# A change to a kernel

A Trainium2 kernel in raw Bass. Each change is traced through the code before it is run; then its result is given, and at the end why.

## The kernel

This version passes the check below. Parts that the changes do not touch are left out, as marked.

~~~python
from contextlib import ExitStack
import concourse.bass as bass
from concourse import mybir
F32 = mybir.dt.float32
F32R = mybir.dt.float32r
I32 = mybir.dt.int32
BF16 = mybir.dt.bfloat16
ALU = mybir.AluOpType
ACT = mybir.ActivationFunctionType
AX = mybir.AxisListType
P = 128
D = 256
KT = D // P
H, HD = 16, 16
WIN = 64
GT = 256
TPG = GT // P
BPG = GT // WIN
HPT = P // HD
QH = HPT // 2
E = 8
# ... lines 22 to 24 left out
K = 2
ZR = D + 2
def expert_tiles(T):
    return -(-((K * T + E * (P - 1)) // P) // 8) * 8
# ... lines 29 to 35 stand in the diff
def layer(nc, x, wqkvo, wgate, bias, wffn, identity, consts, out):
    T = x.shape[0]
    NT = T // P
    NG = T // GT
    GPB = 1024 // GT
    XC = 8
    NS = wffn.shape[1] - E
    NTS = expert_tiles(T)
    REGION = T + P
    GA = 5
    NU = 3
    NW = E + NS
    at, NCONST = constants(T)
    with ExitStack() as ctx:
        def sb(name, shape, dt=F32):
            return ctx.enter_context(nc.sbuf_tensor(name, shape, dt))
        def sem(name):
            return ctx.enter_context(nc.semaphore(name))
        def f(ap):
            return ap.bitcast(F32)
# ... lines 56 to 59 left out
        wF = [sb(f"wF{a}", [P, E + NS, 6 * P], F32R) for a in range(2)]
# ... lines 61 to 64 left out
        probs = sb("probs", [P, 2, KT * HPT * WIN])
# ... lines 66 to 83 left out
        identf = sb("identf", [P, P])
# ... lines 85 to 87 left out
        onesf = sb("onesf", [P, P])
        logits = sb("logits", [P, NT, E])
# ... lines 90 to 92 left out
        before = sb("before", [P, P], BF16)
# ... lines 94 to 100 left out
        picked = sb("picked", [P, K + 1, TPG, E])
        slots = sb("slots", [P, TPG, E])
        slot = sb("slot", [P, GPB, K, TPG], I32)
        fill = sb("fill", [P, ZR])
        fill_at = sb("fill_at", [P, E], I32)
        counts = sb("counts", [P, 4, E])
# ... lines 107 to 113 stand in the diff
        ps = ctx.enter_context(nc.psum_tensor("ps", [P, 8, 512], F32))
        S = [ps[:, 2 * i:2 * i + 2, :] for i in range(2)]
        yo = vm[:, :, :, :, :].rearrange("p a t h d -> p (a t h d)").rearrange("p (b c) -> p b c", b=8)
        vtflat = vt[:, :, :, :, :].rearrange("p a t h d -> p (a t h d)")
        hf = vtflat[:, 0:NU * GT].rearrange("p (a c) -> p a c", a=NU)
        sg = vtflat[:, NU * GT:2 * NU * GT].rearrange("p (a c) -> p a c", a=NU)
        h1 = vtflat[:, 1536:1536 + 4 * P].rearrange("p (a b c) -> p a b c", a=2, b=2)
        ya = [flat[:, c:c + K * TPG * D].rearrange("p (t j d) -> p j t d", j=K, t=TPG) for flat, n in (
            (bd[:, :, :, :, :, :].rearrange("p a m n h q -> p (a m n h q)"), 4),
            (z[:, :, :, :].rearrange("p g t c -> p (g t c)"), 2), (wraw, 2))
# ... lines 124 to 130 stand in the diff
        few = probs[:, 1, 704:704 + E * NT].rearrange("p (e k) -> p e k", e=E)
        def const(name):
            return cst[:, at[name][0]:at[name][0] + at[name][1]]
# ... lines 134 to 137 left out
        zt_order = [g % 2 for g in range(GA)] + [(g - GA) % 5 for g in range(GA, NG)]
        zt_of = [(zt_places[n], s_zt[n], 16 * (zt_order[:g].count(n) + 1)) for g, n in enumerate(zt_order)]
        PV, RT, BANK_A, BANK_B = 4, 5, 6, 7
# ... lines 141 to 171 left out
        s_pv, s_pvc, s_pvT = sem("pv_in_psum"), sem("pv_copied"), sem("pv_by_queries")
        s_rc, s_o, s_oTp = sem("reciprocals"), sem("o_ready"), sem("oT_in_psum")
        s_oTh, s_oTl = sem("oT_hi"), sem("oT_lo")
        s_wo, s_x2 = sem("attention_out_in_psum"), sem("x2_ready")
        s_zTp, s_zTh, s_zTl = sem("zT_in_psum"), sem("zT_hi"), sem("zT_lo")
        s_lgp, s_lg = sem("logits_in_psum"), sem("logits_ready")
        s_zst = sem("zT_stored")
        s_tok = sem("tokens_numbered")
# ... lines 180 to 185 stand in the diff
        s_T, s_zh, s_zl = sem("rows_transposed"), sem("rows_hi"), sem("rows_lo")
        s_g1, s_s1, s_h1 = sem("tile_gate_up"), sem("tile_silu"), sem("tile_hidden")
        s_hT, s_hTh, s_hTl = sem("hidden_transposed"), sem("hiddenT_hi"), sem("hiddenT_lo")
        s_d1, s_y1, s_ds = sem("tile_out"), sem("tile_scaled"), sem("tile_places")
        s_ya = [sem(f"expert_rows_{i}") for i in range(NY)]
        s_yy, s_cb = sem("expert_rows_together"), sem("expert_rows_added")
        s_wG = sem("router_weights_split")
        s_esc = sem("router_scores")
# ... lines 194 to 200 stand in the diff
        zT_dram = nc.dram_tensor("zT_scratch", (NG, P, 2 * KT * GT), F32, kind="Internal").ap()
        def wait_apart(eng, s, value):
# ... lines 203 to 206 left out
        def after(eng, s, value):
            if not isinstance(value, int) or value > 0:
                eng.wait_ge(s, value)
# ... lines 210 to 216 left out
        def sweep_tiles(eng, tile, begin=None):
# ... lines 218 to 224 left out
        def later(q, m, d):
            return 8 * q + m + d, q + (m + d) // 8, (m + d) % 8
        XPC = NT // XC
        with nc.Block() as block:
            @block.sync
            def _(eng):
# ... lines 231 to 233 left out
                eng.dma_start(identf[:, :], identity).then_inc(s_id, 16)
# ... lines 235 to 246 left out
                def load_weights(w):
                    after(eng, s_wFl, 2 * (w - 1))
# ... lines 249 to 254 stand in the diff
                        eng.dma_start(shift[32 * part:P:64, pb, :].rearrange("m (a c) -> m a c", c=32),
                                      negs[32 * part:32 * part + 32, pb, :]).then_inc(s_mr[pb], 16)
                def store_zt(G):
                    eng.wait_ge(s_zTl, G + 1)
                    eng.wait_ge(s_zTh, G + 1)
                    dst = zT_dram[G] if isinstance(G, int) else zT_dram[bass.ds(G, 1), :, :].rearrange("o p c -> p (o c)")
# ... lines 261 to 272 left out
                def epilogue():
                    eng.wait_ge(s_S, BPG * NG)
                    eng.wait_ge(s_zst, 32)
                    for g in range(2):
                        eng.dma_start(f(zt_of[g][0]), zT_dram[g].rearrange("p (a k c) -> p a k c", a=2, k=KT)
                                      ).then_inc(zt_of[g][1], 16)
# ... lines 279 to 286 left out
                for e in range(E):
                    row = eng.snap(fill_regs[e], min_val=0, max_val=E * REGION - P)
                    eng.dma_start(z_slots[bass.ds(row, P), :], fill[:, :]).then_inc(s_fill, 16)
                eng.dma_start(z_slots[E * REGION:E * REGION + P, :], fill[:, :]).then_inc(s_fill, 16)
                eng.wait_ge(s_fill, 16 * (E + 1))
                for c in range(GPB):
                    eng.wait_ge(s_sc[c], 64 * NG // GPB)
# ... lines 294 to 320 left out
            def _(eng):
                count = [0]
                def chain(ins):
                    count[0] += 1
                    ins.then_inc(s_pool, 1)
                    eng.wait_ge(s_pool, count[0])
# ... lines 327 to 351 left out
                chain(eng.tensor_copy(before[:, :], const("before")))
# ... lines 353 to 419 left out
            def _(eng):
                def product(out, lhsT, rhs, start, stop, skip=False):
                    for n, (a, b) in enumerate(((0, 0), (0, 1), (1, 0))):
                        mm = eng.matmul(out, lhsT(a), rhs(b), start=start and n == 0,
                                        stop=stop and n == 2, skip_group_check=skip)
                    return mm
                def bank(n):
                    return ps[:, n, :].rearrange("p (a c) -> p a c", a=2)
                def transposes(src, out_bank, s_done):
                    for k in range(KT):
                        for t in range(TPG):
                            mm = eng.transpose(bank(out_bank)[:, k, t * P:(t + 1) * P],
# ... lines 432 to 436 left out
                def q_of(G, chunks=range(KT), ks=range(KT)):
                    if 0 in chunks and 0 in ks:
                        eng.wait_ge(s_yTl, G + 1)
                    for m in chunks:
                        for k in ks:
                            mm = product(bank(BANK_A)[:, m, :], lambda a: wA[:, a, 0, k, m * P:(m + 1) * P],
# ... lines 443 to 445 left out
                def k_of(G, chunks=range(KT), ks=range(KT), to=BANK_A):
                    if 0 in chunks and 0 in ks and to == BANK_A:
                        eng.wait_ge(s_qs, G + 1)
                    for m in chunks:
                        for k in ks:
                            mm = product(bank(to)[:, m, :], lambda a: wA[:, a, 1, k, m * P:(m + 1) * P],
# ... lines 452 to 455 left out
                def v_of(G, tiles=range(TPG), ks=range(KT), read=s_k):
                    if 0 in tiles and 0 in ks:
                        eng.wait_ge(read, G + 1)
                    for t in tiles:
                        for k in ks:
                            mm = product(bank(BANK_A)[:, t, :], lambda a: yT[:, a, k, t * P:(t + 1) * P],
# ... lines 462 to 464 left out
                def scores_of(b, par, n, mask):
# ... lines 466 to 470 left out
                    for m in range(KT):
                        for c in range(2):
                            mm = eng.matmul(S[n % 2][:, c, m * QH * WIN:(m + 1) * QH * WIN],
# ... lines 474 to 482 left out
                def shift_of(b, g, n):
                    eng.wait_ge(s_mr[n % 2], 32 * (2 * g + n // 2 + 1))
                    for c in range(2):
                        mm = eng.matmul(S[n % 2][:, c, :], onesb[64 * c:64 * c + 64, :], shift[64 * c:64 * c + 64, n % 2, :],
                                        start=False, stop=True, skip_group_check=True)
                    mm.then_inc(s_M, 1)
                def pv_of(b, par, n, wait):
# ... lines 490 to 493 left out
                    for r in range(2 * KT):
                        for i in range(4):
                            h = HPT * (r % 2) + 4 * (r // 2) + i
                            mm = eng.matmul(pv[32 * i:32 * i + 32, r, :], v[:, par, n // 2, h, :],
                                            probs[:, n % 2, h * WIN:(h + 1) * WIN], start=True, stop=True)
                    mm.then_inc(s_pv, 1)
                def pvT_of(b):
                    eng.wait_ge(s_pvc, b + 1)
                    for c in range(KT):
                        mm = eng.transpose(ps[:, PV, (KT + c) * P:(KT + c + 1) * P], pvs[:, c * P:(c + 1) * P],
                                           identf[:, :])
                    mm.then_inc(s_pvT, 1)
                def oT_of(b):
                    eng.wait_ge(s_o, b + 1)
                    eng.transpose(o_T, o[:, :], identf[:, :]).then_inc(s_oTp, 1)
                def wo_of(G, tiles=range(TPG)):
# ... lines 510 to 512 left out
                    for t in tiles:
                        for c in range(2):
                            mm = product(bank(BANK_B)[:, t, :], lambda a: oT[:, a, c, 2 * t:2 * t + 2, :].rearrange("p b q -> p (b q)"),
                                         lambda b: wA[:, b, 3, c, :], c == 0, c == 1)
                        mm.then_inc(s_wo, 1)
                def zT_of(G, c):
                    eng.wait_ge(s_x2, TPG * (G + 1))
                    eng.wait_ge(s_yz[1], TPG * (G + 1))
                    after(eng, s_lg, G)
                    transposes(z[:, c], BANK_B, s_zTp)
                def logits_of(G, tiles=range(TPG)):
                    if 0 in tiles:
                        eng.wait_ge(s_zTl, G + 1)
                    for t in tiles:
                        for k in range(KT):
                            for a in range(2):
                                mm = eng.matmul(ps[:, BANK_B, 16 * t:16 * t + 16], zT[:, a, k, t * P:(t + 1) * P],
                                                wG[:, a, k, :, :].rearrange("p a e -> p (a e)"),
                                                start=(k == 0 and a == 0), stop=(k == KT - 1 and a == 1))
                    if TPG - 1 in tiles:
                        mm.then_inc(s_lgp, 1)
                def places_of(G):
                    eng.wait_ge(s_rk, 8 * (G + 1))
                    after(eng, s_ix, G)
                    one = [sel[:, bass.ds(TPG * G + t, 1), :].rearrange("p o e -> p (o e)") for t in range(TPG)]
                    out = [ps[:, RT, 256 + E * t:256 + E * (t + 1)] for t in range(TPG)]
                    eng.matmul(out[0], before[:, :], one[0], start=True, stop=False)
                    eng.matmul(out[0], onesb[:, :], seen[:, :], start=False, stop=True)
                    eng.matmul(out[1], before[:, :], one[1], start=True, stop=False)
                    eng.matmul(out[1], onesb[:, :], one[0], start=False, stop=False)
                    eng.matmul(out[1], onesb[:, :], seen[:, :], start=False, stop=True).then_inc(s_cum, 1)
                def step(g, turn, place, par, old, ahead):
                    for n in range(BPG):
                        b = BPG * g + n
                        n2, par2 = (n + 1) % BPG, par if n < BPG - 1 else 1 - par
                        if ahead or n < BPG - 1:
# ... lines 549 to 554 left out
                            first = n == BPG - 1 and place == GPB - 1
# ... lines 556 to 598 left out
                def prologue():
# ... lines 600 to 614 left out
                    scores_of(0, 0, 0, mask_first)
                    eng.wait_ge(s_v, 1)
# ... lines 617 to 685 stand in the diff
                    eng.wait_ge(s_zin[m], 16 * (q + 1))
                    after(eng, s_zl, t - 1)
# ... lines 688 to 695 stand in the diff
                        mm = product(ps[:, m % 2, 0:2 * P], lambda a: z1[:, m % 2, a, k * P:(k + 1) * P],
                                     lambda b: weights(e, b, 2 * k * P, 2 * (k + 1) * P), k == 0, k == KT - 1)
                    mm.then_inc(s_g1, 1)
                def hidden_T(t, q, m):
                    eng.wait_ge(s_h1, t + 1)
                    if isinstance(t, int) and t == 1:
# ... lines 702 to 709 stand in the diff
                    after(eng, s_y1, t - 1)
                    product(ps[:, 2 + m % 2, 0:D], lambda a: hT[:, m % 2, a, :],
                            lambda b: weights(e, b, 4 * P, 6 * P), True, True).then_inc(s_d1, 1)
                def tile(q, m, first, last):
# ... lines 714 to 735 stand in the diff
                    if i + 2 < NS * NG:
                        gate_up(i + 2)
                    down(i)
            @block.scalar
            def _(eng):
                def flat(ap):
                    return ap.rearrange("p a k c -> p (a k c)")
                def hi_of(dst, src_bank, s_in, s_out, G):
                    eng.wait_ge(s_in, G + 1)
                    eng.copy(dst, ps[:, src_bank, :].rearrange("p (a c) -> p a c", a=2)).then_inc(s_out, 1)
                def v_copy(G, par, parts=(0, 1, 2, 3)):
# ... lines 747 to 752 left out
                    if 1 in parts:
                        eng.copy(vm[64:P, par, :, :, 0:HD], src[0:64])
                        eng.copy(vm[0:64, par, 1, :, 0:HD], src[64:P, 0])
                        eng.copy(vm[0:64, 1 - par, 0, :, 0:HD], src[64:P, 1]).then_inc(s_v, 1)
                def q_copy(G):
                    eng.wait_ge(s_qp, G + 1)
                    eng.copy(qs[:, :], ps[:, BANK_A, :]).then_inc(s_qs, 1)
# ... lines 760 to 767 left out
                def k_copy(G, par, at=BANK_A):
                    eng.wait_ge(s_kp, G + 1)
                    eng.copy(kT[:, par, :, 1:BPG + 1, :].rearrange("p k b c -> p k (b c)"),
                             ps[:, at, :].rearrange("p (a c) -> p a c", a=2)).then_inc(s_k, 1)
# ... lines 772 to 787 left out
                def step(g, turn, place, par, old, ahead):
                    for n in range(BPG):
# ... lines 790 to 804 left out
                        if n == 3 and 2 <= g < NW + 2:
                            w = g - 2
                            eng.wait_ge(s_wf[w % 2], 16 * (w // 2 + 1))
                            eng.copy(wF[0][:, weights_at(w), :], wraw_of[:, w % 2, :]).then_inc(s_wFh, 1)
# ... lines 809 to 816 left out
                        if n == 1 and ahead:
                            q_by_heads(g + 1, 1 - par, (3,))
                            eng.wait_ge(s_k, g + 1)
                            eng.copy(kT[:, 1 - par, :, 0, :], kT[:, par, :, BPG, :]).then_inc(s_halo, 1)
                        if n == 2 and ahead:
                            v_copy(g + 1, 1 - par, (1, 2, 3))
                def prologue():
# ... lines 824 to 834 left out
                    k_copy(0, 0, BANK_B)
                    q_by_heads(0, 0, (0, 1), 1)
# ... lines 837 to 879 stand in the diff
                    after(eng, s_g1, t - 1)
                    eng.copy(z1[:, m % 2, 0, :], ps[:, 4 + m % 2, 0:D]).then_inc(s_zh, 1)
# ... lines 882 to 885 left out
                for n in range(2, 5):
                    g = GA + n
                    eng.dma_start(f(zt_of[g][0]), zT_dram[g].rearrange("p (a k c) -> p a k c", a=2, k=KT)
                                  ).then_inc(zt_of[g][1], 16)
                def silu(t, q, m):
                    eng.wait_ge(s_g1, t + 1)
                    after(eng, s_h1, t - 1)
                    eng.activation(h1[:, m % 2, 0, :], ps[:, m % 2, 0:P], ACT.Silu).then_inc(s_s1, 1)
                def hidden_hi(t, q, m):
                    eng.wait_ge(s_hT, t + 1)
                    after(eng, s_d1, t - 1)
                    eng.copy(hT[:, m % 2, 0, :], ps[:, 6 + m % 2, 0:P]).then_inc(s_hTh, 1)
                def scaled(t, q, m):
# ... lines 899 to 901 left out
                    eng.activation(yo[:, m, :], ps[:, 2 + m % 2, 0:D], ACT.Copy, scale=w).then_inc(s_y1, 1)
                def tile(q, m, first, last):
                    if not (last and m >= 6):
                        rows_hi(*later(q, m, 2))
                    if not (last and m == 7):
                        silu(*later(q, m, 1))
                    hidden_hi(*later(q, m, 0))
                    if not (first and m == 0):
                        scaled(*later(q, m, -1))
                silu(0, 0, 0)
# ... lines 912 to 923 stand in the diff
                    eng.wait_ge(s_in, G + 1)
                    eng.tensor_tensor(dst, ps[:, src_bank, :].rearrange("p (a c) -> p a c", a=2), f(hi),
                                      ALU.subtract).then_inc(s_out, 1)
                def statistics(which, G):
                    for t in range(TPG):
                        eng.bn_stats(stats[:, which, t, :], xs[:, bass.ds(TPG * G + t, 1), :].rearrange("p o d -> p (o d)")
# ... lines 930 to 933 left out
                def normalise(which, G, c=0):
                    eng.wait_ge(s_rs[which], G + 1)
                    for t in range(TPG):
                        eng.tensor_scalar((y, z[:, c])[which][:, t, 0:D],
                                          xs[:, bass.ds(TPG * G + t, 1), :].rearrange("p o d -> p (o d)"),
                                          mv[:, which, t, 0:1], rstd[:, which, t:t + 1], ALU.subtract, ALU.mult
                                          ).then_inc(s_yz[which], 1)
                    if which == 1:
                        eng.tensor_copy(z[:, c, :, D], cst[:, bass.ds(TPG * G, TPG)]).then_inc(s_tok, 1)
# ... lines 943 to 946 left out
                def neg_max(b, n):
# ... lines 948 to 953 left out
                    eng.tensor_tensor(negs[32:64, n % 2, :], negm[:, n % 2, :], negs[0:32, n % 2, :],
                                      ALU.subtract).then_inc(s_nl, 1)
                def o_of(b):
# ... lines 957 to 959 left out
                    eng.tensor_tensor(o[:, :].rearrange("p (h d) -> p h d", h=HPT), pvT[:, :, 0:HD],
                                      rden[:, :].unsqueeze(2).to_broadcast([P, HPT, HD]), ALU.mult).then_inc(s_o, 1)
                def oT_lo(b, n):
                    eng.wait_ge(s_oTh, b + 1)
                    eng.tensor_tensor(oT[:, 1, :, n, :], o_T.rearrange("p (c q) -> p c q", c=2), f(oT[:, 0, :, n, :]),
                                      ALU.subtract).then_inc(s_oTl, 1)
# ... lines 966 to 994 left out
                def ranks(G):
                    link(eng.tensor_tensor(cmp_gt[:, :, :, :], cmp_gt[:, :, :, :], cmp_eq[:, :, :, :], ALU.add), 8 * G + 5)
                    link(eng.tensor_reduce(rank[:, :, :], cmp_gt[:, :, :, :], AX.X, ALU.add), 8 * G + 6)
                    after(eng, s_ix, G - 1)
                    eng.tensor_scalar(sel[:, bass.ds(TPG * G, TPG), :], rank[:, :, :], 1.0 * K, None,
                                      ALU.is_lt).then_inc(s_rk, 1)
                    eng.tensor_tensor(chosen[:, G % 2, :, :, :], rank[:, :, :].unsqueeze(1).to_broadcast([P, K, TPG, E]),
                                      const("choice").unsqueeze(2).unsqueeze(3).to_broadcast([P, K, TPG, E]),
                                      ALU.is_equal).then_inc(s_rk, 1)
                def places_copy(G):
                    eng.wait_ge(s_cum, G + 1)
                    after(eng, s_ix, G)
                    eng.tensor_tensor(slots[:, :, :], ps[:, RT, 256:256 + TPG * E].rearrange("p (t e) -> p t e", e=E),
                                      const("region").unsqueeze(1).to_broadcast([P, TPG, E]), ALU.add).then_inc(s_sl, 1)
# ... lines 1009 to 1057 left out
                def prologue():
# ... lines 1059 to 1065 left out
                    def weights_lo(w):
                        eng.wait_ge(s_wA, w + 1)
                        eng.tensor_tensor(wA[:, 1, w, :, :].rearrange("p k c -> p (k c)"), wraw[:, w * 512:(w + 1) * 512],
                                          f(wA[:, 0, w, :, :]).rearrange("p k c -> p (k c)"), ALU.subtract).then_inc(s_wAl, 1)
# ... lines 1070 to 1077 left out
                    for h in range(2, QH):
                        eng.tensor_scalar(bd[:, 0, :, :, h, :], qs[:, :].rearrange("p (m n q) -> p m n q", m=KT, n=BPG),
                                          const("quad")[:, h:h + 1], None, ALU.mult).then_inc(s_bd2, 1)
# ... lines 1081 to 1089 left out
                    eng.tensor_copy(wG[:, 0, :, 0, :], graw[:, :, :]).then_inc(s_wG, 1)
                    eng.tensor_copy(wG[:, 1, :, 0, :], graw[:, :, :]).then_inc(s_wG, 1)
                    eng.wait_ge(s_wG, 3)
# ... lines 1093 to 1117 stand in the diff
                    chain(eng.tensor_copy(tokens, ps[:, RT, 288:288 + E]))
                    eng.tensor_tensor(fill_at[:, :], tokens, const("region"), ALU.add).then_inc(s_fo, 1)
                    chain(eng.tensor_tensor(few, tokens.unsqueeze(2).to_broadcast([P, E, NT]),
                                           const("tile_rows").unsqueeze(1).to_broadcast([P, E, NT]), ALU.is_gt))
                    chain(eng.tensor_reduce(tiles, few, AX.X, ALU.add))
                    chain(eng.tensor_tensor(few[:, :, 0:E], tiles.unsqueeze(1).to_broadcast([P, E, E]),
# ... lines 1124 to 1142 stand in the diff
                    chain(eng.tensor_tensor(esc, esc, sel[:, :, :], ALU.mult))
                    chain(eng.tensor_reduce(token_sum, esc, AX.X, ALU.add))
                def weight_sums():
                    chain(eng.tensor_scalar(token_sum, token_sum, 1e-8, None, ALU.add))
                    chain(eng.reciprocal(token_sum, token_sum))
                    chain(eng.tensor_tensor(esc, esc, token_sum.unsqueeze(2).to_broadcast([P, NT, E]), ALU.mult))
                    eng.tensor_reduce(wsum, esc.rearrange("p t e -> p e t"), AX.X, ALU.add).then_inc(s_cs, 1)
                def mean_weights():
                    eng.wait_ge(s_tot, 1)
# ... lines 1152 to 1211 stand in the diff
                    eng.tensor_tensor(z1[:, m % 2, 1, :], ps[:, 4 + m % 2, 0:D], f(z1[:, m % 2, 0, :]),
                                      ALU.subtract).then_inc(s_zl, 1)
                def hidden(t, q, m):
                    eng.wait_ge(s_s1, t + 1)
                    after(eng, s_hT, t - 1)
                    eng.tensor_tensor(h1[:, m % 2, 1, :], h1[:, m % 2, 0, :], ps[:, m % 2, P:2 * P], ALU.mult).then_inc(s_h1, 1)
                def hidden_lo(t, q, m):
                    eng.wait_ge(s_hTh, t + 1)
                    eng.tensor_tensor(hT[:, m % 2, 1, :], ps[:, 6 + m % 2, 0:P], f(hT[:, m % 2, 0, :]),
                                      ALU.subtract).then_inc(s_hTl, 1)
                def destinations(t, q, m):
                    eng.wait_ge(s_zin[m], 16 * (q + 1))
                    after(eng, s_ysc[m], 16 * q)
                    eng.tensor_scalar(dest[:, m:m + 1], zin[:, m, D + 1:D + 2], tile_e[:, t:t + 1], zin[:, m, D:D + 1],
                                      ALU.not_equal, ALU.add).then_inc(s_ds, 1)
# ... lines 1227 to 1235 left out
                accumulate(GA - 1)
                hidden(0, 0, 0)
                sweep_tiles(eng, tile)
                def combined(g):
                    eng.wait_ge(s_yy, g + 1)
# ... lines 1241 to 1258 stand in the diff
    from concourse import mybir as my
    from concourse.bass_utils import run_bass_kernel_spmd
    def transposed(w):
        return w.T.reshape(KT, P, w.shape[0]).transpose(1, 0, 2)
# ... lines 1263 to 1268 left out
    def expert(gate, up, down):
# ... lines 1270 to 1275 left out
    T = x.shape[0] * x.shape[1]
    e, p = np.arange(E), np.arange(P)
    values = {
        "token": K * (p[:, None] + P * np.arange(T // P)),
        "before": p[:, None] < p,
        "region": e * (T + P),
        "expert": e,
        "lower": (e[:, None] > e).reshape(-1),
        "upto": (e[:, None] >= e).reshape(-1),
        "tile_rows": P * np.arange(T // P),
# ... lines 1286 to 1291 stand in the diff
    for name, (c, w) in at.items():
        consts[:, c:c + w] = values[name]
# ... lines 1294 to 1309 left out
~~~

## The check

Each version is built for the chip and then run in the instruction-level simulator with its race detector on. The run must end, and the outputs must be finite and agree with the reference within bounds. A version can fail by a data race, a semaphore race, a deadlock, NaN or inf, wrong values, a read of memory that it has not written, or a refusal by the build. The simulator fills memory that was never written with NaN and refuses most reads of bytes that still belong to an earlier tile.

## Change 1, to the kernel above

~~~diff
--- before.py
+++ after.py
@@ -29,7 +29,7 @@
 def constants(T):
     at, c = {}, 0
     for name, n in (("token", T // P), ("before", P), ("region", E), ("expert", E), ("lower", E * E),
-                    ("upto", E * E), ("tile_rows", T // P), ("tile", expert_tiles(T)), ("choice", K), ("quad", HPT // 2)):
+                    ("upto", E * E), ("tile_rows", T // P), ("tile", expert_tiles(T)), ("choice", K), ("quad", HPT // 2), ("index", 1)):
         at[name] = (c, n)
         c += n
     return at, c
@@ -107,7 +107,7 @@
         tile_e, tile_w = sb("tile_e", [P, NTS]), sb("tile_w", [P, NTS])
         tile_ei, tile_row = sb("tile_ei", [P, NTS + 2], I32), sb("tile_row", [P, NTS], I32)
         dest = sb("dest", [P, 8], I32)
-        hh = sb("hh", [P, NU, 2, GT], F32R)
+        wD = sb("wD", [P, NS, 2 * P])
         wAflat = wA[:, :, :, :, :].rearrange("p a w k c -> p (a w k c)")
         z1 = wAflat[:, 0:2 * 2 * D].rearrange("p (b a c) -> p b a c", b=2, a=2)
         hT = wAflat[:, 2048:2048 + 2 * 2 * P].rearrange("p (b a c) -> p b a c", b=2, a=2)
@@ -124,7 +124,9 @@
             for c in range(0, n * K * TPG * D, K * TPG * D)]
         NY = len(ya)
         zin = z[:, :, :, :].rearrange("p g t c -> p (g t) c")
-        table = [probs[:, i, 0:NTS * E].rearrange("p (t e) -> p t e", e=E) for i in range(2)]
+        fit, fit_tiles = probs[:, 0, 0:E], probs[:, 0, E:2 * E]
+        e_col, start_col, off_col, row_col, w_col = (probs[:, 0, 16 + i:17 + i] for i in range(5))
+        diag = [probs[:, 0, 64 + NTS * i:64 + NTS * (i + 1)] for i in range(3)]
         esc = probs[:, 0, 640:640 + NT * E].rearrange("p (t e) -> p t e", e=E)
         token_sum = probs[:, 0, 896:896 + NT]
         wsum = probs[:, 1, 640:640 + E]
@@ -180,6 +182,8 @@
         s_pl = sem("places_step")
         s_rk, s_cum, s_sl, s_ix, s_sc = (sem("ranking_step"), sem("places_in_psum"), sem("places_copied"),
                                          sem("slots_ready"), [sem(f"rows_scattered_{i}") for i in range(GPB)])
+        s_dg, s_tb, s_dw, s_wb = (sem("table_columns"), sem("table_in_psum"), sem("weight_column"), sem("tile_weights_in_psum"))
+        s_wD = sem("shared_down_weights_loaded")
         s_cnt, s_fo, s_fill, s_tab, s_tw = (sem("counts_in_psum"), sem("fill_places"), sem("tiles_filled"),
                                             sem("tile_table"), sem("tile_weights"))
         s_zin, s_ysc = [sem(f"rows_loaded_{i}") for i in range(8)], [sem(f"rows_out_{i}") for i in range(8)]
@@ -194,7 +198,7 @@
         s_rt, s_cs, s_tot = sem("routing_step"), sem("column_sums"), sem("totals_in_psum")
         s_wFh, s_wFl = sem("expert_weights_hi"), sem("expert_weights_lo")
         s_gu, s_sg = sem("gate_up_in_psum"), sem("silu_ready")
-        s_hf, s_hh, s_hl = sem("hidden_ready"), sem("hidden_hi"), sem("hidden_lo")
+        s_hf = sem("hidden_ready")
         s_yd, s_acc, s_out = sem("ffn_out_in_psum"), sem("rows_accumulated"), sem("out_stored")
         z_slots = nc.dram_tensor("z_slots", (E * REGION + P, ZR), F32, kind="Internal").ap()
         y_rows = nc.dram_tensor("y_rows", (K * T, D), F32, kind="Internal").ap()
@@ -249,6 +253,7 @@
                     eng.dma_start(wraw_of[:, w % 2, :], wffn[:, weights_at(w), :]).then_inc(s_wf[w % 2], 16)
                 load_weights(0)
                 load_weights(1)
+                eng.dma_start(wD[:, :, :], wffn[:, E:E + NS, 4 * P:6 * P]).then_inc(s_wD, 16)
                 def load_mrow(b, pb):
                     for part, ready in enumerate((s_nh, s_nl)):
                         eng.wait_ge(ready, b + 1)
@@ -617,69 +622,77 @@
                     yT_of(1)
                     maxima_T(0, None)
                     eng.wait_ge(s_setup, 1)
-                def gate_up(i):
+                def gate_up(i, halves=range(2)):
                     g, e = i // NS, i % NS
                     if e == 0:
                         eng.wait_ge(zt_of[g][1], zt_of[g][2])
                     after(eng, s_hf, i - 2)
-                    for c in range(2):
+                    for c in halves:
                         for k in range(KT):
                             mm = product(bank(unit_banks[i % NU])[:, c, :],
                                          lambda a: wF[a][:, E + e, (2 * k + c) * P:(2 * k + c + 1) * P],
                                          lambda b: zt_of[g][0][:, b, k, :], k == 0, k == KT - 1)
-                    mm.then_inc(s_gu, 1)
+                    if 1 in halves:
+                        mm.then_inc(s_gu, 1)
                 def down(i):
                     g, e = i // NS, i % NS
-                    eng.wait_ge(s_hl, i + 1)
+                    eng.wait_ge(s_hf, i + 1)
                     if e == 0:
                         after(eng, s_acc, g - 1)
                     for t in range(TPG):
-                        mm = product(bank(2 + (g + GA) % 2)[:, t, :], lambda a: hh[:, i % NU, a, t * P:(t + 1) * P],
-                                     lambda b: wF[b][:, E + e, 4 * P:6 * P], e == 0 and t == 0, e == NS - 1, True)
+                        mm = eng.matmul(bank(2 + (g + GA) % 2)[:, t, :], hf[:, i % NU, t * P:(t + 1) * P], wD[:, e, :],
+                                        start=e == 0 and t == 0, stop=e == NS - 1, skip_group_check=True)
                     mm.then_inc(s_yd, 1)
                 def epilogue():
                     pv_of(BPG * NG - 1, 1, BPG - 1, True)
+                    pvT_of(BPG * NG - 1)
                     logits_of(NG - 2)
-                    pvT_of(BPG * NG - 1)
+                    oT_of(BPG * NG - 1)
                     eng.wait_ge(s_wFl, 2 * NW)
-                    gate_up(0)
-                    oT_of(BPG * NG - 1)
-                    gate_up(1)
+                    eng.wait_ge(s_wD, 16)
+                    gate_up(0, (0,))
                     eng.wait_ge(s_lg, NG - 1)
                     wo_of(NG - 1)
+                    gate_up(0, (1,))
+                    gate_up(1)
+                    places_of(NG - 2)
                     gate_up(2)
-                    places_of(NG - 2)
+                    zT_of(NG - 1, GPB - 1)
                     down(0)
-                    gate_up(3)
+                    gate_up(3, (0,))
+                    logits_of(NG - 1)
+                    gate_up(3, (1,))
                     down(1)
-                    zT_of(NG - 1, GPB - 1)
                     gate_up(4)
-                    down(2)
-                    logits_of(NG - 1)
-                    gate_up(5)
-                    down(3)
                     eng.wait_ge(s_rk, 8 * NG)
                     eng.wait_ge(s_ix, NG - 1)
                     for n, column in enumerate((sel[:, NT - 2, :], sel[:, NT - 1, :], seen[:, :])):
                         mm = eng.matmul(ps[:, RT, 288:288 + E], onesb[:, :], column, start=n == 0, stop=n == 2)
                     mm.then_inc(s_cnt, 1)
                     places_of(NG - 1)
+                    down(2)
+                    gate_up(5)
+                    eng.wait_ge(s_dg, 1)
+                    eng.matmul(ps[:, BANK_B, 64:64 + 2 * NTS], onesf[:, :], probs[:, 0, 64:64 + 2 * NTS],
+                               start=True, stop=True).then_inc(s_tb, 1)
+                    down(3)
                     gate_up(6)
                     down(4)
                     gate_up(7)
+                    eng.wait_ge(s_cs, 1)
+                    eng.matmul(ps[:, BANK_B, 0:E], onesf[:, :], wsum, start=True, stop=True).then_inc(s_tot, 1)
                     down(5)
                     gate_up(8)
+                    eng.wait_ge(s_dw, 1)
+                    eng.matmul(ps[:, BANK_B, 256:256 + NTS], onesf[:, :], diag[2], start=True, stop=True).then_inc(s_wb, 1)
                     down(6)
                     gate_up(9)
-                    down(7)
-                    eng.wait_ge(s_cs, 1)
-                    eng.matmul(ps[:, BANK_B, 0:E], onesf[:, :], wsum, start=True, stop=True).then_inc(s_tot, 1)
-                    down(8)
-                    down(9)
+                    for i in range(7, NS * GA):
+                        down(i)
                 sweep(eng, step, prologue, epilogue)
-                expert_regs = [eng.alloc_register(f"expert_{m}") for m in range(8)]
-                def experts_of(first, half):
-                    eng.load(expert_regs[4 * half:4 * half + 4], tile_ei[0:1, bass.ds(first, 4)])
+                expert_regs = [eng.alloc_register(f"expert_{m}") for m in range(16)]
+                def experts_of(q):
+                    eng.load(expert_regs[8 * (q % 2):8 * (q % 2) + 8], tile_ei[0:1, bass.ds(8 * q, 8)])
                 def weights(e, a, c0, c1):
                     return wF[a][:, bass.ds(e, 1), c0:c1].rearrange("p o c -> p (o c)")
                 def rows_T(t, q, m):
@@ -688,8 +701,8 @@
                     for k in range(KT):
                         mm = eng.transpose(ps[:, 4 + m % 2, k * P:(k + 1) * P], zin[:, m, k * P:(k + 1) * P], identf[:, :])
                     mm.then_inc(s_T, 1)
-                def tile_gate_up(t, q, m, reg):
-                    e = eng.snap(expert_regs[reg % 8], min_val=0, max_val=E - 1)
+                def tile_gate_up(t, q, m):
+                    e = eng.snap(expert_regs[t % 16], min_val=0, max_val=E - 1)
                     eng.wait_ge(s_zl, t + 1)
                     after(eng, s_h1, t - 1)
                     for k in range(KT):
@@ -702,8 +715,8 @@
                         eng.wait_ge(s_tw, 1)
                     after(eng, s_hTl, t - 1)
                     eng.transpose(ps[:, 6 + m % 2, 0:P], h1[:, m % 2, 1, :], identf[:, :]).then_inc(s_hT, 1)
-                def tile_down(t, q, m, reg):
-                    e = eng.snap(expert_regs[reg % 8], min_val=0, max_val=E - 1)
+                def tile_down(t, q, m):
+                    e = eng.snap(expert_regs[t % 16], min_val=0, max_val=E - 1)
                     eng.wait_ge(s_hTl, t + 1)
                     if t < 2:
                         eng.wait_ge(s_acc, GA - 1 + t)
@@ -714,22 +727,20 @@
                     if not (last and m >= 6):
                         rows_T(*later(q, m, 2))
                     if not (last and m == 7):
-                        tile_gate_up(*later(q, m, 1), m + 1)
-                    if m == 1:
-                        experts_of(8 * q + 4, 1)
-                    if m == 5 and not last:
-                        experts_of(8 * q + 8, 0)
+                        tile_gate_up(*later(q, m, 1))
+                    if m == 1 and not last:
+                        experts_of(q + 1)
                     hidden_T(*later(q, m, 0))
                     if not (first and m == 0):
-                        tile_down(*later(q, m, -1), m + 7)
+                        tile_down(*later(q, m, -1))
                 rows_T(0, 0, 0)
                 rows_T(1, 0, 1)
-                experts_of(0, 0)
-                tile_gate_up(0, 0, 0, 0)
+                experts_of(0)
+                tile_gate_up(0, 0, 0)
                 sweep_tiles(eng, tile)
                 eng.wait_ge(s_h1, NTS)
                 gate_up(NS * GA)
-                tile_down(NTS - 1, NTS // 8 - 1, 7, 7)
+                tile_down(NTS - 1, NTS // 8 - 1, 7)
                 eng.wait_ge(s_y1, NTS)
                 gate_up(NS * GA + 1)
                 for i in range(NS * GA, NS * NG):
@@ -837,43 +848,30 @@
                     weights_hi(3)
                     v_copy(0, 0)
                     hi_of(yT[:, 0, :, :], BANK_A, s_yTp, s_yTh, 1)
+                def load_zt(i):
+                    g = i // NS
+                    for n in [n for n in range(g + 1, NG) if zt_order[n] == zt_order[g]][:1]:
+                        eng.dma_start(f(zt_of[n][0]), zT_dram[n].rearrange("p (a k c) -> p a k c", a=2, k=KT)
+                                      ).then_inc(zt_of[n][1], 16)
                 def silu_of(i):
                     eng.wait_ge(s_gu, i + 1)
                     after(eng, s_hf, i - 2)
                     eng.activation(sg[:, i % NU, :], ps[:, unit_banks[i % NU], 0:GT], ACT.Silu).then_inc(s_sg, 1)
-                def hidden_hi_of(i):
-                    eng.wait_ge(s_hf, i + 1)
-                    after(eng, s_yd, i - 2)
-                    eng.copy(hh[:, i % NU, 0, :], hf[:, i % NU, :]).then_inc(s_hh, 1)
-                    g = i // NS
                     if i % NS == NS - 1:
-                        later_groups = [n for n in range(g + 1, NG) if zt_order[n] == zt_order[g]][:1]
-                        for n in later_groups:
-                            eng.dma_start(f(zt_of[n][0]), zT_dram[n].rearrange("p (a k c) -> p a k c", a=2, k=KT)
-                                          ).then_inc(zt_of[n][1], 16)
+                        load_zt(i)
                 def epilogue():
                     zT_hi(NG - 2, True)
                     pv_copy(BPG * NG - 1)
                     oT_hi(BPG * NG - 1, BPG - 1)
-                    silu_of(0)
-                    silu_of(1)
-                    silu_of(2)
-                    hidden_hi_of(0)
-                    silu_of(3)
-                    hidden_hi_of(1)
+                    for i in range(3):
+                        silu_of(i)
                     zT_hi(NG - 1, True)
-                    silu_of(4)
-                    hidden_hi_of(2)
-                    silu_of(5)
-                    hidden_hi_of(3)
-                    for i in range(4, NS * GA - 2):
-                        silu_of(i + 2)
-                        hidden_hi_of(i)
-                        if i == 4:
-                            eng.wait_ge(s_rk, 8 * NG)
-                            eng.activation(esc, logits[:, :, :], ACT.Sigmoid).then_inc(s_esc, 1)
-                    hidden_hi_of(NS * GA - 2)
-                    hidden_hi_of(NS * GA - 1)
+                    for i in range(3, 5):
+                        silu_of(i)
+                    eng.wait_ge(s_rk, 8 * NG)
+                    eng.activation(esc, logits[:, :, :], ACT.Sigmoid).then_inc(s_esc, 1)
+                    for i in range(5, NS * GA):
+                        silu_of(i)
                 sweep(eng, step, prologue, epilogue)
                 def rows_hi(t, q, m):
                     eng.wait_ge(s_T, t + 1)
@@ -912,12 +910,8 @@
                 eng.wait_ge(s_tw, 1)
                 sweep_tiles(eng, tile)
                 scaled(NTS - 1, NTS // 8 - 1, 7)
-                silu_of(NS * GA)
-                silu_of(NS * GA + 1)
                 for i in range(NS * GA, NS * NG):
-                    if i + 2 < NS * NG:
-                        silu_of(i + 2)
-                    hidden_hi_of(i)
+                    silu_of(i)
             @block.vector
             def _(eng):
                 def lo_of(dst, hi, src_bank, s_in, s_out, G):
@@ -1093,25 +1087,19 @@
                     eng.tensor_tensor(wG[:, 0, :, 1, :], graw[:, :, :], f(wG[:, 0, :, 0, :]), ALU.subtract).then_inc(s_wG, 1)
                 def hidden_of(i):
                     eng.wait_ge(s_sg, i + 1)
-                    after(eng, s_hl, i - 2)
+                    after(eng, s_yd, i - 2)
                     u = i % NU
                     eng.tensor_tensor(hf[:, u, :], sg[:, u, :], ps[:, unit_banks[u], GT:2 * GT], ALU.mult).then_inc(s_hf, 1)
                 def accumulate(g):
                     eng.wait_ge(s_yd, NS * (g + 1))
                     xg = xs[:, TPG * g:TPG * (g + 1), :].rearrange("p t d -> p (t d)")
                     eng.tensor_tensor(xg, xg, ps[:, 2 + (g + GA) % 2, :], ALU.add).then_inc(s_acc, 1)
-                def hidden_lo_of(i):
-                    u = i % NU
-                    eng.wait_ge(s_hh, i + 1)
-                    eng.tensor_tensor(hh[:, u, 1, :], hf[:, u, :], f(hh[:, u, 0, :]), ALU.subtract).then_inc(s_hl, 1)
                 count = [0]
                 def chain(ins):
                     count[0] += 1
                     ins.then_inc(s_rt, 1)
                     eng.wait_ge(s_rt, count[0])
                 tokens, tiles, tiles_end, mean_w = (counts[:, i, :] for i in range(4))
-                def over_tiles(ap):
-                    return ap.unsqueeze(1).to_broadcast([P, NTS, E])
                 def count_tiles():
                     eng.wait_ge(s_cnt, 1)
                     eng.wait_ge(s_pv, BPG * NG)
@@ -1124,19 +1112,20 @@
                                            const("upto").rearrange("p (e f) -> p e f", e=E), ALU.mult))
                     chain(eng.tensor_reduce(tiles_end, few[:, :, 0:E], AX.X, ALU.add))
                 def tile_table():
-                    chain(eng.tensor_tensor(table[0], const("tile").unsqueeze(2).to_broadcast([P, NTS, E]),
-                                           over_tiles(tiles_end), ALU.is_ge))
-                    chain(eng.tensor_reduce(tile_e[:, :], table[0], AX.X, ALU.add))
-                    chain(eng.tensor_tensor(table[0], table[0], over_tiles(tiles), ALU.mult))
-                    chain(eng.tensor_reduce(tile_w[:, :], table[0], AX.X, ALU.add))
+                    chain(eng.tensor_scalar(fit, tiles_end, const("index"), None, ALU.is_le))
+                    chain(eng.tensor_reduce(e_col, fit, AX.X, ALU.add))
+                    chain(eng.tensor_tensor(fit_tiles, fit, tiles, ALU.mult))
+                    chain(eng.tensor_reduce(start_col, fit_tiles, AX.X, ALU.add))
+                    chain(eng.tensor_scalar(off_col, start_col, const("index"), -1.0 * P, ALU.subtract, ALU.mult))
+                    chain(eng.tensor_scalar(row_col, e_col, 1.0 * REGION, off_col, ALU.mult, ALU.add))
+                    eng.tensor_scalar(diag[0], identf[:, 0:NTS], e_col, None, ALU.mult)
+                    eng.tensor_scalar(diag[1], identf[:, 0:NTS], row_col, None, ALU.mult).then_inc(s_dg, 1)
                 def tile_places():
-                    chain(eng.tensor_tensor(tile_w[:, :], const("tile"), tile_w[:, :], ALU.subtract))
-                    chain(eng.tensor_scalar(table[0][:, :, 0], tile_e[:, :], 1.0 * REGION, None, ALU.mult))
-                    chain(eng.tensor_scalar(tile_w[:, :], tile_w[:, :], 1.0 * P, None, ALU.mult))
-                    chain(eng.tensor_tensor(tile_w[:, :], tile_w[:, :], table[0][:, :, 0], ALU.add))
                     chain(eng.memset(tile_ei[:, :], 0))
-                    chain(eng.tensor_scalar(tile_ei[:, 0:NTS], tile_e[:, :], 1.0 * (E - 1), None, ALU.min))
-                    chain(eng.tensor_scalar(tile_row[:, :], tile_w[:, :], 1.0 * E * REGION, None, ALU.min))
+                    eng.wait_ge(s_tb, 1)
+                    chain(eng.tensor_scalar(tile_row[:, :], ps[:, BANK_B, 64 + NTS:64 + 2 * NTS], 1.0 * E * REGION, None, ALU.min))
+                    chain(eng.tensor_scalar(tile_ei[:, 0:NTS], ps[:, BANK_B, 64:64 + NTS], 1.0 * (E - 1), None, ALU.min))
+                    chain(eng.tensor_copy(tile_e[:, :], ps[:, BANK_B, 64:64 + NTS]))
                     eng.memset(h1[:, 0, 0, 0:1], 0.0).then_inc(s_tab, 1)
                 def token_weights():
                     eng.wait_ge(s_esc, 1)
@@ -1152,60 +1141,54 @@
                     chain(eng.tensor_scalar(mean_w, tokens, 1.0, None, ALU.max))
                     chain(eng.reciprocal(mean_w, mean_w))
                     chain(eng.tensor_tensor(mean_w, mean_w, ps[:, BANK_B, 0:E], ALU.mult))
+                def weight_column():
+                    chain(eng.tensor_scalar(fit, const("expert"), e_col, None, ALU.is_equal))
+                    chain(eng.tensor_tensor(fit, fit, mean_w, ALU.mult))
+                    chain(eng.tensor_reduce(w_col, fit, AX.X, ALU.add))
+                    eng.tensor_scalar(diag[2], identf[:, 0:NTS], w_col, None, ALU.mult).then_inc(s_dw, 1)
                 def tile_weights():
-                    chain(eng.tensor_tensor(table[1], tile_e[:, :].unsqueeze(2).to_broadcast([P, NTS, E]),
-                                           over_tiles(const("expert")), ALU.is_equal))
-                    chain(eng.tensor_tensor(table[1], table[1], over_tiles(mean_w), ALU.mult))
-                    eng.tensor_reduce(tile_w[:, :], table[1], AX.X, ALU.add).then_inc(s_tw, 1)
+                    eng.wait_ge(s_wb, 1)
+                    eng.tensor_copy(tile_w[:, :], ps[:, BANK_B, 256:256 + NTS]).then_inc(s_tw, 1)
                 def epilogue():
                     def zT_lo(G):
                         lo_of(zT[:, 1, :, :], zT[:, 0, :, :], BANK_B, s_zTh, s_zTl, G)
                     zT_lo(NG - 2)
                     o_of(BPG * NG - 1)
                     logits_add(NG - 2)
+                    oT_lo(BPG * NG - 1, BPG - 1)
                     comparisons(NG - 2)
-                    oT_lo(BPG * NG - 1, BPG - 1)
-                    ranks(NG - 2)
                     residual(NG - 1)
                     statistics(1, NG - 1)
+                    ranks(NG - 2)
+                    hidden_of(0)
+                    normalise(1, NG - 1, 3)
+                    hidden_of(1)
                     places_copy(NG - 2)
-                    hidden_of(0)
-                    hidden_of(1)
-                    hidden_lo_of(0)
-                    normalise(1, NG - 1, 3)
+                    zT_lo(NG - 1)
                     hidden_of(2)
-                    hidden_lo_of(1)
-                    hidden_lo_of(2)
-                    accumulate(0)
-                    zT_lo(NG - 1)
-                    hidden_of(3)
-                    hidden_lo_of(3)
                     logits_add(NG - 1)
                     comparisons(NG - 1)
                     ranks(NG - 1)
+                    accumulate(0)
+                    count_tiles()
+                    places_copy(NG - 1)
+                    hidden_of(3)
+                    tile_table()
                     hidden_of(4)
-                    hidden_lo_of(4)
-                    places_copy(NG - 1)
-                    count_tiles()
+                    tile_places()
+                    hidden_of(5)
                     accumulate(1)
-                    hidden_of(5)
-                    hidden_lo_of(5)
-                    tile_table()
-                    hidden_of(6)
-                    hidden_lo_of(6)
-                    tile_places()
-                    accumulate(2)
-                    hidden_of(7)
-                    hidden_lo_of(7)
                     token_weights()
                     weight_sums()
+                    hidden_of(6)
+                    accumulate(2)
+                    mean_weights()
+                    weight_column()
+                    hidden_of(7)
                     hidden_of(8)
-                    hidden_lo_of(8)
                     accumulate(3)
-                    mean_weights()
+                    tile_weights()
                     hidden_of(9)
-                    hidden_lo_of(9)
-                    tile_weights()
                 sweep(eng, step, prologue, epilogue)
                 def rows_lo(t, q, m):
                     eng.wait_ge(s_zh, t + 1)
@@ -1241,18 +1224,17 @@
                     eng.wait_ge(s_acc, max(g, GA - 1) + 1)
                     eng.tensor_tensor(xs[:, TPG * g:TPG * (g + 1), :], xs[:, TPG * g:TPG * (g + 1), :],
                                       ya[g % NY][:, 0, :, :], ALU.add).then_inc(s_cb, 1)
-                for i in range(NG):
-                    for e in range(NS):
-                        if i < NG - GA:
-                            hidden_of(NS * (GA + i) + e)
-                            if e == 0 and i:
-                                combined(i - 1)
-                            hidden_lo_of(NS * (GA + i) + e)
-                    if 0 < i <= NG - GA:
-                        accumulate(GA + i - 1)
-                    if i >= NG - GA:
-                        combined(i - 1)
-                combined(NG - 1)
+                turns = {5 * g // 4 + 3: g for g in range(NG)}
+                for n in range(NS * (NG - GA)):
+                    hidden_of(NS * GA + n)
+                    if n % 2 and n > 1:
+                        accumulate(GA + (n - 3) // 2)
+                    if n in turns:
+                        combined(turns[n])
+                accumulate(NG - 1)
+                for g in range(NG):
+                    if 5 * g // 4 + 3 >= NS * (NG - GA):
+                        combined(g)
 def kernel(**inputs):
     import numpy as np
     import concourse.bacc as bacc
@@ -1286,6 +1268,7 @@
         "tile": np.arange(expert_tiles(T)),
         "choice": np.arange(K),
         "quad": p[:, None] // HD % QH == np.arange(QH),
+        "index": p[:, None],
     }
     at, n = constants(T)
     consts = np.zeros((P, n), np.float32)
~~~

### Trace

1. Hunks in order.
- `constants`: adds "index", one column.
- Buffers: `hh` goes, `wD` [128, NS, 256] F32 comes.
- `table` becomes `fit`, the five columns and `diag` in `probs[:, 0]`.
- Semaphores `s_dg, s_tb, s_dw, s_wb, s_wD` come; `s_hh, s_hl` go.
- sync: loads `wD`.
- PE: `gate_up` by halves, `down` as plain F32 matmuls from `hf`, epilogue reordered, two new table matmuls in BANK_B.
- PE tile loop: 16 expert registers.
- ACT: `hidden_hi_of` dropped, `load_zt` moved into `silu_of`.
- DVE: `hidden_lo_of` dropped, table built by partition, epilogue reordered, last loop rebuilt around `turns`.
- Host: "index" values.

2. Sizes. `gate_up(9)` beside `range(7, NS * GA)` with GA = 5 gives NS = 2. `esc` occupies 640 to 640 + 8·NT and `token_sum` starts at 896, so NT is at most 32. `XPC = NT // XC` suggests a multiple of 8, and `zT_dram[g]` with g = GA + 4 = 9 needs NG of at least 10. NT = 32 fills the layout exactly: T = 4096, NG = 16, NTS = ceil(9208/128) = 72. NT = 24 would also fit but leaves a gap; the shape of `x` itself is not printed. SBUF shrinks: `hh` was 6144 bytes a partition, `wD` is 2048.

3. Is the new table right? With NTS = 72 the three `diag` pieces lie at 64–136, 136–208 and 208–280, below `esc` at 640. Partition p stands for tile p: `fit` = (tiles_end <= p), `e_col` counts them, `off_col` = (start − p)·(−128), `row_col` = e·4224 + off. A ones matrix times a diagonal puts each tile's value on all partitions. Rows 72 to 127 multiply identity zeros by finite columns. "index" is written by the host before use. `wD` is loaded before `eng.wait_ge(s_wD, 16)` on PE. The values hold.

4. Are the BANK_B uses ordered? The table matmul waits `s_dg`, behind `logits_add(NG - 1)` on DVE. The totals matmul waits `s_cs`, which follows the chained reads in `tile_places`. The weights matmul waits `s_dw`, after `mean_weights`. `hidden_T` at t = 1 waits `s_tw`. Columns 64–208, 0–8 and 256–328 sit within one 512-column bank. Each PE write follows the DVE read before it.

5. `hf` reuse: `hidden_of(i)` waits `s_yd` at i − 2, so down(i − 3), the last reader of slot i % 3, is finished. For i = 3 that is down(0). `down(i)` waits `s_hf` at i + 1. `load_zt(i)` is issued after `s_gu` reaches i + 1, when gate_up(i), the last reader of that group's zT, is done. Splitting a gate_up leaves the first half's finished sums intact: by the Trainium skill's PSUM page, a starting matmul clears bits, not data.

6. RT bank. PE issues the count matmul with `s_cnt`, then `places_of(NG - 1)`, whose waits (`s_rk` 8·NG, `s_ix` NG − 1) are already met. Earlier, DVE ran `places_copy(NG - 1)`, which waits `s_cum`, before `count_tiles`. Now `count_tiles` comes first and reads `ps[:, RT, 288:288 + E]` after only `s_cnt` and `s_pv`. Nothing orders that read against PE's writes at RT 256–272. The bytes differ, but the bank and partitions are the same. The skill's PSUM page says TensorE writing and VectorE reading one bank and quadrant at once is a collision, disjoint columns included. Whether they meet depends on timing: DVE may still be in `accumulate(0)` while the few small matmuls pass. This is a possible fault.

7. Does the epilogue finish?
- hidden_of(0) needs gate_up(0)'s second half, after `wo_of`, which needs `oT_lo`, issued early.
- normalise(1, 15) then lets `zT_of(15)` go; zT_hi follows silu_of(2), whose gate_up(2) is before it.
- The table matmul waits for tile_table, behind hidden_of(3), whose gate_up(3) is earlier.
- accumulate(1) needs down(3), after the table matmul; `s_cs` follows it.
- accumulate(2) needs down(5), after the totals matmul.
- accumulate(3) needs down(7), after gate_up(9), which needs `s_hf` 7, given by hidden_of(6).

No cycle there.

8. Expert registers: `experts_of(q + 1)` at m = 1 overwrites the half used by q − 1, whose last use, `tile_down(8q - 1)`, was issued at m = 0. At m = 7 tile 8q + 8 reads the new half. `t % 16` needs a Python t; the existing `if t < 2` does too. The body of `sweep_tiles` is left out.

9. The last DVE loop. `turns = {5 * g // 4 + 3: g ...}` for NG = 16 maps n = 3, 4, 5, 6, 8, 9, 10, 11, 13, 14, 15, 16, 18, 19, 20, 21 to g = 0 to 15. The loop runs n = 0 to 21 (NS·11 = 22). `accumulate(GA + (n - 3) // 2)` runs at odd n from 3. `accumulate(GA - 1)` before the sweep brings `s_acc` to 5.
- n = 3: accumulate(5), `s_acc` 6; combined(0) needs 5. Met.
- n = 10: last accumulate was (8) at n = 9, `s_acc` 9; combined(6) needs 7. Met.
- n = 18: accumulate(12) at n = 17, `s_acc` 13; combined(12) needs 13. Met exactly.
- n = 19: accumulate(13), `s_acc` 14; combined(13) needs 14. Met.
- n = 20: even, no accumulate. combined(14) issues `eng.wait_ge(s_acc, max(g, GA - 1) + 1)`, that is 15, while `s_acc` stands at 14.

10. Can another engine supply the fifteenth increment? The printed increment of `s_acc` is in `accumulate`, on DVE. accumulate(14) comes at n = 21, behind this wait in DVE's own stream, and accumulate(15) after the loop. So DVE blocks for ever at n = 20. Even past it, combined(15) at n = 21 would need 16 with 15 present. The trailing `for g` loop, meant for late groups, catches none, since 21 < 22. With NG = 12 it would catch g = 9 and up, and no wait would stick; the `probs` layout of step 2 points to 16.

11. Weighing. The self-wait at n = 20 holds on every schedule once NG = 16. The RT overlap of step 6 depends on timing and on bank-level checking, though it comes earlier in the run. The forecast is that the run hangs with DVE waiting for `s_acc` 15; second in likelihood is a bank conflict on RT.

Verdict before the run: it deadlocks (chance of passing: 6 in 100).

### Result

The version failed with a data race.

~~~text
PsumBankConflict: PSUM bank conflict (core 0): DVE READ(ps) and the earlier PE WRITE(ps) both use PSUM bank 5, partitions 0-31, and nothing orders them: the earlier instruction is PE instruction #2975 and engine DVE is only synchronized with PE instructions through #2970.
Prior Instruction I-6004 :  PE Matmult out=[dt.float32@ps_set+2824:[[4096, 128], [1, 8]]] in=[dt.bfloat16@seen_set:[[8, 128], [1, 8]], dt.bfloat16@onesb_set:[[128, 128], [1, 128]]] start_tensor_calc=False stop_tensor_calc=True tile_size=(128, 128) tile_position=(0, 0)  update:S[places_in_psum]++1
Current Instruction I-13625 : DVE TensorCopy wait:S[pv_in_psum]>=64 out=[dt.float32@counts_set:[[32, 128], [1, 8]]] in=[dt.float32@ps_set+2848:[[4096, 128], [1, 8]]]  update:S[routing_step]++1
~~~

## Trying a fix

Step 6 found it: TensorCopy I-13625, which writes `tokens`, reads ps 2848, bank 5, unordered with I-6004 of `places_of(NG - 1)` at 2824. Steps 9 and 10 also hold: `pv_in_psum` at 64 equals BPG * NG, hence NG = 16. Both orders need mending.

~~~diff
--- before.py
+++ after.py
@@ -1171,6 +1171,6 @@
                     ranks(NG - 1)
                     accumulate(0)
+                    places_copy(NG - 1)
                     count_tiles()
-                    places_copy(NG - 1)
                     hidden_of(3)
                     tile_table()
@@ -1225,5 +1225,5 @@
                     eng.tensor_tensor(xs[:, TPG * g:TPG * (g + 1), :], xs[:, TPG * g:TPG * (g + 1), :],
                                       ya[g % NY][:, 0, :, :], ALU.add).then_inc(s_cb, 1)
-                turns = {5 * g // 4 + 3: g for g in range(NG)}
+                turns = {5 * g // 4 + 3: g for g in range(NG - 2)}
                 for n in range(NS * (NG - GA)):
                     hidden_of(NS * GA + n)
@@ -1233,7 +1233,6 @@
                         combined(turns[n])
                 accumulate(NG - 1)
-                for g in range(NG):
-                    if 5 * g // 4 + 3 >= NS * (NG - GA):
-                        combined(g)
+                for g in range(NG - 2, NG):
+                    combined(g)
 def kernel(**inputs):
     import numpy as np
~~~

With `places_copy(NG - 1)` first, its `s_cum` wait covers all RT matmuls before `count_tiles` reads. PE reaches them without anything DVE issues later. Groups 0 to 13 keep their turns, each after its `accumulate`; groups 14 and 15 follow `accumulate(NG - 1)`, so `s_acc` stands at 16 and all sixteen `s_cb` increments remain. The main risk is another hazard in left-out DMA code or reused buffers, hidden by the early stop; passing remains likelier. Chance of passing: 83 in 100.

The patched version passed the check.

The pass shows that the three hunks together suffice. The hang was never seen in a run, so no run tested the second and third hunks alone, and the patched version was not run on a chip. The patch cures both orders. It gives up running `count_tiles` ahead of the last `s_cum`, and `combined(14)` now follows `accumulate(NG - 1)`, a little later than needed: after `accumulate(14)` would do.

## Why change 1 failed

The rule is that any unordered use of one PSUM bank and quadrant by two engines is a conflict, at disjoint columns too. The message applies it. The Trainium skill's page on PSUM says that a TensorE write and a VectorE read that meet there raise an error, and that the reader mostly gets wrong data. A chip is therefore open to harm if the two overlap in time; not run.

Before the change, `places_copy(NG - 1)` stood ahead of `count_tiles()`. Its `eng.wait_ge(s_cum, G + 1)` asks for 16, which only the last places matmul posts, so the later read for `tokens` was ordered as well.

The second fault's rule is that an engine cannot pass a wait for an increment that it issues itself further on. Before the change, turns 1 to 10 called `combined(i - 1)` ahead of `accumulate(GA + i - 1)`, but `s_acc` already stood at GA + i - 1, that is i + 4, and the wait asks for at most the larger of i and 5. Turn 11 called `accumulate(15)` first, and `combined(10)` to `combined(15)` all came after it, so each wait on `s_acc` was met.

The trace in hindsight. Step 6 found the exact pair, the missing `s_cum` wait and the rule. Step 11 then went wrong: it called the overlap dependent on "timing and on bank-level checking" and put the hang first. It assumed without support that the race would be reported only if the accesses met in simulated time. Step 6 itself had shown that no wait orders them, and the read stands in the epilogue, well before the loop that hangs.

Step 2 left NG = 16 as likely; the wait for 64 in the message settles it, since BPG is 4. Step 2's formula for NTS is not the code's: `expert_tiles` floors 9208/128 to 71 and rounds that up to a multiple of 8, which also gives 72.

The hang of steps 9 and 10 recounts correctly, but no run reached it: the first version stopped at the race, and the patched version no longer has it, since there `combined(14)` and `combined(15)` follow `accumulate(NG - 1)`.

To carry over. When a reordering moves a PSUM access, read or write, ahead of another wait on the same engine, check whether that wait was what ordered it against another engine's accesses to the same bank and quadrant, disjoint columns included. Under this checker a missing order is itself the failure, so rank it by where it stands in the run and not by whether the two are likely to meet.
